# A change to a kernel

A Trainium2 kernel in raw Bass. Each change is traced through the code before it is run; then its result is given, and at the end why.

## The inputs

From the reference program:

~~~python
kernel_name = 'mk_xattn_ffn_d1_seqx_r4_0aba3b'
~~~

The reference program's inputs, by name, type and shape:

~~~text
x: float32 [32, 128, 256]
ctx_1024: float32 [32, 128, 256]
L0_xattn_Wq: float32 [256, 256]
L0_xattn_bq: float32 [256]
L0_xattn_Wk: float32 [256, 256]
L0_xattn_bk: float32 [256]
L0_xattn_Wv: float32 [256, 256]
L0_xattn_bv: float32 [256]
L0_xattn_Wd: float32 [256, 256]
L0_xattn_bd: float32 [256]
L0_ffn_w_red: float32 [256, 16]
L0_ffn_wg: float32 [8, 16]
L0_ffn_W1: float32 [8, 256, 512]
L0_ffn_b1: float32 [8, 512]
L0_ffn_W2: float32 [8, 512, 256]
L0_ffn_b2: float32 [8, 256]
~~~

## The kernel

This version passes the check below. Parts that the changes do not touch are left out, as marked.

~~~python
import concourse.bass as bass
from concourse import mybir
from contextlib import ExitStack
P = 128
C = 256
NH = 16
HD = C // NH
NT = 32
NTOK = NT * P
NE = 8
HID = 512
NG = 16
KC = C // P
# ... lines 14 to 25 left out
NB = P // NH
NC_ = NB // 2
NG_ = NH
# ... lines 29 to 36 left out
R1 = 20
NH1 = R1 // 2
S1 = (R1 * P - NE * (P - 1)) // P + 1
S2 = NS - S1
# ... lines 41 to 44 left out
MIX_AT = NS - 3 - MIX
FAR = 64.0 * P
ROUND = 1.5 * 2.0 ** 23 * P
LAST = NT + 9
FIRST = NT + 2
HOLD = NT - CR
ROUTE = R1 + 7
SLOTS_AT = {t: (t - FIRST,) for t in range(FIRST, LAST + 1)}
NEXT = LAST + 1 - FIRST
MATRIX_AT = (21, 23, 25, 27, 27, 29, 29, 31, 31, 32, 32, 33, 33, 33, 34, 34)
# ... lines 55 to 61 stand in the diff
ROWS_FIRST = 2
DOUBLE = 3
TAKEN_BY_SCALAR = (6, 7, 8, 9, 10, 11)
SCORES_AT = NEXT + 1
# ... lines 66 to 73 stand in the diff
        "scaled score st0 va0 va1 ve rs oh cnt rv selr selp selk invmm texp idg ids ig isc yo yb "
        "oh_a cnt_a cnt_r rv_a selr_a selp_a selk_a invmm_a texp_a idg_a taken_a "
        "gat0 gat1 gat2 gat3 gat4 gat5 xg sca0 sca1 sca2 sca3 w1s w1a gT gsum rsc up hid htr second gtr gel down").split()
def live(t):
    return 0 <= t < NT
def slotted(s):
    return 0 <= s < NS
def mixed(s):
    return MIX_AT <= s < MIX_AT + MIX
def column(s):
    return s if s < MIX_AT else s + NS - MIX_AT - MIX if mixed(s) else s - MIX
def units(s):
    return [S1 + WHOLE + 2 * (s - MIX_AT) + h for h in range(2)] if mixed(s) else [column(s)]
def build(nc, x, xc, wkvT, wqT, wdT, Wd, bkvq, bd, bd_col, w_redT, wgT_in, wg, W1b, W2, b2, out):
    f32, bf16, i32 = mybir.dt.float32, mybir.dt.bfloat16, mybir.dt.int32
    ALU, ACT, AX = mybir.AluOpType, mybir.ActivationFunctionType, mybir.AxisListType.X
    qkv_scr = nc.dram_tensor("qkv_scr", [NT // 2, P, NH, 2, W3], f32, kind="Internal").ap()
    row_scr = nc.dram_tensor("row_scr", [NTOK, ROW], f32, kind="Internal").ap()
    es = ExitStack()
    with es:
        def sb(name, shape, dt=f32):
            return es.enter_context(nc.sbuf_tensor(name, shape, dt))
        S = {n: es.enter_context(nc.semaphore(n)) for n in SEMS}
# ... lines 97 to 108 left out
        mask4 = sb("mask4", [P, NC_])
# ... lines 110 to 112 left out
        io_e = sb("io_e", [P, NT, NE])
        io_m = sb("io_m", [P, NE, NT])
# ... lines 115 to 122 left out
        seg_a = sb("seg_a", [P, NE, R1])
# ... lines 124 to 127 left out
        qkv = [sb(f"qkv{k}", [P, NH, 2, W3]) for k in range(2)]
        ql = [sb(f"ql{k}", [P, NH, 2, W3]) for k in range(2)]
        pad = sb("pad", [P, 3, 4 * C])
        x0 = sb("x0", [P, 2 * NH * P])[:, :]
        kx = x0[:, 0:2 * NG_ * NC_ * HD].rearrange("p (k n) -> p k n", k=2)
        cp = [sb(f"cp{k}", [P, KC, P]) for k in range(2)]
        ax = sb("ax", [P, NG_ * NC_ * HD])
        a2 = [sb(f"a2{k}", [P, C]) for k in range(2)]
        mx = sb("mx", [P, NH])
        sm = sb("sm", [P, NH])
        rsm = sb("rsm", [P, NH])
        oT = sb("oT", [P, KC, P])
# ... lines 140 to 146 left out
        glog = sb("glog", [P, NT, NE])
# ... lines 148 to 150 left out
        bT, bQ, bKV, bO, bY, bA, bL, bX = (bank(n) for n in ("bT", "bQ", "bKV", "bO", "bY", "bA", "bL", "bX"))
        lg = bL[:, 0:C].rearrange("p (g j) -> p g j", g=NH)
# ... lines 153 to 169 left out
        oh = sb("oh", [P, NT, NE], bf16)
        idg = sb("idg", [P, NSP], i32)
        ids = sb("ids", [P, NSP], i32)
        texp = sb("texp", [P, S1 + UNITS], i32)
        ohe = oh[:, :, :].rearrange("p n e -> p e n")
        ohe_a = oh[:, 0:R1, :].rearrange("p n e -> p e n")
# ... lines 176 to 183 left out
        selk_a = [r0[:, 1536 + 320 * k:1856 + 320 * k].bitcast(bf16)[:, 0:3 * S1 * NH1]
                  .rearrange("p (w k n) -> p w k n", w=3, k=S1) for k in range(2)]
        key_a, top_a, inc_a, gtm_a = early(2176, R1, NE), early(2368, R1), early(2400, NE, R1), early(2592, NE, R1)
        pre_a = early(2176, NE, R1)
        full, finc, fexc, pinc, pexc = (early(2784 + 8 * k, NE) for k in range(5))
        exc_a, slot_a, lim_a = early(2824, NE, R1), early(3016, NE, R1), early(3208, NE, R1)
        pos_a, rnd_a = early(3400, R1), early(3432, R1)
        posr_a, posk_a = (early(3568 + 16 * k, 16).bitcast(bf16)[:, 0:R1] for k in range(2))
        tcmp_a, tsum_a, inv2_a = early(3600, S1, NE), early(3744, S1), early(3768, S1)
# ... lines 193 to 196 left out
        key, top, inc, gtm = late(0, NT - R1, NE), late(96, NT - R1), late(128, NE, NT), late(384, NE, NT)
        rest, texc, shift, over, rank, delta, unit = (late(640 + 8 * k, NE) for k in range(7))
        both, inc2 = late(2240, 2 * NE), late(2256, 2 * NE)
        til, odd, tinc, oinc = both[:, 0:NE], both[:, NE:2 * NE], inc2[:, 0:NE], inc2[:, NE:2 * NE]
        last8, far = late(2272, NE), late(2280, R1)
# ... lines 202 to 222 left out
        def spread(in_):
            return in_.unsqueeze(2).broadcast_to((P, NG_, NC_, HD))
        def quarter(t):
            return t.rearrange("p (g c i) -> p g c i", g=NG_, c=NC_)
        mask_k = mask4[:, :].unsqueeze(1).unsqueeze(3).broadcast_to((P, NG_, NC_, HD))
        def sync_setup(eng):
            eng.dma_start(wT[:, :, 2 * C:3 * C], wqT).then_inc(S["ld_wq"], 16)
            eng.dma_start(wT[:, :, 0:2 * C], wkvT).then_inc(S["ld_wkv"], 16)
            eng.dma_start(bqkv[:, :, :].rearrange("p k c -> p (k c)"), bkvq.broadcast_to((P, 3 * C))
                          ).then_inc(S["ld_b"], 16)
        def sync_setup_output(eng):
            eng.dma_start(wst, Wd.rearrange("(a p) c -> p a c", p=P)).then_inc(S["ld_wo"], 16)
            eng.dma_start(wD[:, :, 0:C], wdT).then_inc(S["ld_wd"], 16)
            eng.dma_start(bdb[:, 0:C], bd.rearrange("(o n) -> o n", o=1).broadcast_to((P, C))).then_inc(S["ld_bd"], 16)
# ... lines 237 to 260 left out
        def sync_row(eng, g):
            if live(g):
# ... lines 263 to 269 left out
        def sync_attention(eng):
            sync_inputs(eng)
            for t in range(LAST + 2):
                p = t // 2
                if live(t) and t % 2 == 1:
# ... lines 275 to 280 left out
                if live(t) and t % 2 == 1:
# ... lines 282 to 285 left out
                    for h in range(2):
                        eng.dma_start(ql[p % 2][64 * h:64 * (h + 1), :, :, :],
                                      qkv_scr[p].rearrange("(h c g) x w d -> h x c g (w d)", h=2, c=NC_)[h]
                                      ).then_inc(S[f"ld_q{p % 2}"], 16)
                if not live(t) or t % 2 == 0:
                    sync_matrices(eng, t)
                m = t - B2_IN
                if 0 <= m < B2_PARTS:
# ... lines 294 to 296 left out
                    eng.dma_start(b2b[:, m * h:(m + 1) * h], b2.rearrange("e c -> (e c)").rearrange("(o n) -> o n", o=1)
                                  [:, m * h:(m + 1) * h].broadcast_to((P, h))).then_inc(S["ld_b2"], 16)
# ... lines 299 to 313 left out
        def pool_constants(eng):
# ... lines 315 to 320 left out
            eng.affine_select(out=tri[:, :], in_=tri[:, :], compare_op=ALU.is_gt, fill=-1.0, base=0,
# ... lines 322 to 325 left out
            eng.iota(io_e[:, :, :], [[0, NT], [-1, NE]], base=NE, channel_multiplier=0,
                     allow_small_or_imprecise_dtypes=True)
            eng.iota(io_m[:, :, :], [[0, NE], [P, NT]], base=0, channel_multiplier=0,
# ... lines 329 to 340 left out
        def pool_context(eng, a):
            if live(a):
# ... lines 343 to 348 left out
                for k in range(KC):
                    i_ = eng.tensor_copy(cp[a % 2][:, k, :].rearrange("p (e c h g) -> p e c h g", e=2, c=NC_, h=2),
                                         xcT[:, a % XC, KC + k, :].rearrange("p (h c e g) -> p e c h g", e=2, c=NC_, h=2))
                i_.then_inc(S["cp"], 1)
        def pool_expand(eng, t, z):
# ... lines 354 to 356 left out
            if z > 1:
                eng.wait_ge(S["qk"], z - 1)
            if z == 1:
                eng.wait_ge(S["gx"], 1)
            if 0 <= t - ROUTE - 1 < len(PIECES):
                done, count = PIECES[t - ROUTE - 1]
                eng.wait_ge(S[done], count)
            eng.tensor_tensor(quarter(kx[:, z % 2, :]), spread(ql[z // 2 % 2][:, :, z % 2, 0:HD]), mask_k,
                              ALU.mult).then_inc(S["kx"], 1)
# ... lines 366 to 372 stand in the diff
                if not live(z):
                    pool_context(eng, t + 1)
                if live(n) or live(d):
                    if live(n):
                        eng.wait_ge(S["va0"], n + 1)
                    if live(d):
                        eng.wait_ge(S["va1"], d + 1)
                    eng.tensor_scalar(ve[:, :], va[:, 1:3], EPS, None, ALU.add).then_inc(S["ve"], 1)
                    eng.wait_ge(S["ve"], t + 2)
                    eng.tensor_tensor(cat[d % CR][:, RS:RX + 1], ve[:, :], half2[:, :], ALU.pow).then_inc(S["rs"], 1)
                if live(d):
                    eng.wait_ge(S["rs"], t + 2)
                    eng.tensor_scalar(cat[d % CR][:, NB_:NB_ + 1], cat[d % CR][:, EXT - 1:EXT],
# ... lines 386 to 392 stand in the diff
                    pool_ffn(eng, 0)
                if live(v):
                    if v == 0:
                        eng.wait_ge(S["ld_bd"], 16)
                        eng.wait_ge(S["gxs"], 1)
                    eng.wait_ge(S["qad"], v + 1)
                    eng.tensor_tensor(xt[:, v % XR, :], xt[:, v % XR, :], bdb[:, :], ALU.add).then_inc(S["xb"], 1)
                if live(w):
                    eng.wait_ge(S["gm"], w + 1)
                    eng.tensor_scalar(glog[:, w, :], cat[w % CR][:, C:C + NE], gm[:, :], None,
                                      ALU.add).then_inc(S["gsub"], 1)
# ... lines 404 to 406 left out
        def pool_ffn(eng, s):
            c = s - 4
            gathers = (s,) if s < DOUBLE else (s, s + 1) if s == DOUBLE else (s + 1,)
            if s + 1 != S1:
                for a in gathers:
                    pool_gather(eng, a)
            if slotted(c):
# ... lines 414 to 416 left out
                eng.tensor_copy(isc[k][:, :], (idg if c < S1 else ids)[:, column(c):column(c) + 1]).then_inc(S["isc"], 1)
# ... lines 418 to 423 left out
            if s + 1 == S1:
                pool_gather(eng, S1)
        def pool_gather(eng, a):
            if a == 0:
                eng.wait_ge(S["idg_a"], 1)
                for k in range(CR):
                    eng.wait_ge(S[f"st_r{k}"], len(range(k, R1, CR)) * 16)
            if a == S1:
# ... lines 432 to 435 left out
            if slotted(a):
# ... lines 437 to 444 left out
                eng.indirect_dma_start(gr[k], None, row_scr[0:R1 * P] if a < S1 else row_scr,
# ... lines 446 to 450 left out
        def vector_setup(eng):
            eng.memset(pad[:, :, :], 0.0).then_inc(S["pad0"], 1)
            eng.wait_ge(S["iotas"], 1)
            for wide, row, n in ((io_r, io_r1, P), (io_k, io_k1, NSP)):
                eng.tensor_copy(wide[:, :, :], row[:, :].unsqueeze(2).broadcast_to((P, n, NT // 2))
                                ).then_inc(S["wide"], 1)
            eng.wait_ge(S["ld_g"], 16)
            eng.tensor_tensor(wgs, wgb, wgb, ALU.mult).then_inc(S["gsq"], 1)
            eng.wait_ge(S["gsq"], 1)
            eng.tensor_reduce(nr2[:, :], wgs.rearrange("p (e g) -> p e g", e=NE), AX,
# ... lines 461 to 464 left out
            eng.tensor_tensor(wT[:, :, 2 * C:3 * C], wT[:, :, 2 * C:3 * C],
                              bX[:, 0:C].unsqueeze(1).broadcast_to((P, KC, C)), ALU.add).then_inc(S["wTq"], 1)
            eng.wait_ge(S["ld_gr"], 16)
            eng.tensor_reduce(wsum[:, :], wrT, AX, ALU.add, negate=True).then_inc(S["ctr0"], 1)
            eng.wait_ge(S["ctr0"], 1)
            eng.scalar_tensor_tensor(wrc[0:NG, :, :].rearrange("p a c -> p (a c)"), wsum[:, :].broadcast_to((NG, C)),
                                     1.0 / C, wrT, ALU.mult, ALU.add).then_inc(S["ctr"], 1)
            eng.wait_ge(S["ident"], 1)
            eng.tensor_reduce(mask4[:, :], ident[:, :].rearrange("p (x c) -> p c x", c=NC_), AX,
                              ALU.add).then_inc(S["mask4"], 1)
            eng.wait_ge(S["gpow"], 1)
            eng.wait_ge(S["gmm"], 1)
            eng.tensor_tensor(gate[:, :, 0:NE], bY[:, C:C + KC * NE].rearrange("p (a e) -> p a e", a=KC),
                              nri[:, :].unsqueeze(1).broadcast_to((P, KC, NE)), ALU.mult).then_inc(S["gate"], 1)
        def shared(s1):
            return s1 + 7 < STEADY
# ... lines 481 to 487 stand in the diff
            return sum(1 for s in range(s1 + 1) if blocks(s) > 0)
        def expand(eng, s1):
# ... lines 490 to 495 stand in the diff
                    eng.wait_ge(S["mask4"], 1)
                eng.tensor_tensor(quarter(ax[:, :])[:, :, b:, :],
                                  bA[:, 0:C].rearrange("p (g i) -> p g i", g=NG_).unsqueeze(2)
                                  .broadcast_to((P, NG_, NC_ - b, HD)),
                                  mask4[:, b:].unsqueeze(1).unsqueeze(3).broadcast_to((P, NG_, NC_ - b, HD)),
                                  ALU.mult).then_inc(S["axv"], 1)
        def normed(eng, s0):
            eng.wait_ge(S["exp"], s0 + 1)
            eng.tensor_reduce(sm[:, :].rearrange("p (r c) -> p r c", c=NC_),
                              pr.rearrange("p (r j c) -> p r c j", j=NH, c=NC_), AX, ALU.add).then_inc(S["sm"], 1)
# ... lines 506 to 510 left out
            eng.tensor_tensor(a2[s0 % 2][:, :].rearrange("p (r j c) -> p r j c", j=NH, c=NC_),
                              pr.rearrange("p (r j c) -> p r j c", j=NH, c=NC_),
                              rsm[:, :].rearrange("p (r c) -> p r c", c=NC_).unsqueeze(2)
                              .broadcast_to((P, NC_, NH, NC_)), ALU.mult).then_inc(S["norm"], 1)
# ... lines 515 to 536 left out
        def vector_q(eng, a):
            eng.wait_ge(S["qq"], a + 1)
            eng.wait_ge(S["rs"], a + 1)
            eng.scalar_tensor_tensor(record(a)[:, 1, :, :], bQ[:, 0:C].rearrange("p (x c) -> p x c", c=HD),
                                     cat[(a - 10) % CR][:, RX:RX + 1],
                                     bqkv[:, 2, :].rearrange("p (x c) -> p x c", c=HD), ALU.mult, ALU.add)
# ... lines 543 to 545 left out
        def vector_attention(eng):
            for t in range(LAST + 1):
# ... lines 548 to 557 left out
                    eng.wait_ge(S["gx"], 1)
                    eng.wait_ge(S["ld_bd"], 16)
                    eng.tensor_copy(bdb[:, C:EXT], bY[:, 304:304 + NL])
                    eng.tensor_copy(wD[:, :, C:EXT], bY[:, 320:320 + KC * NL].rearrange("p (a e) -> p a e", a=KC)
                                    ).then_inc(S["gxs"], 1)
                if live(s0):
                    eng.wait_ge(S["qk"], s0 + 1)
                    eng.tensor_reduce(mx[:, :], lg, AX, ALU.max).then_inc(S["mx"], 1)
                    eng.wait_ge(S["mx"], s0 + 1)
                    eng.tensor_tensor(lg, lg, mx[:, :].unsqueeze(2).broadcast_to((P, NH, NH)),
# ... lines 568 to 573 stand in the diff
                    eng.wait_ge(S["wd"], w + 1)
                    eng.wait_ge(S["xb"], w + 1)
                    if w >= CR:
                        eng.wait_ge(S[f"st_r{w % CR}"], w // CR * 16)
                    eng.tensor_tensor(cat[w % CR][:, 0:EXT], bY[:, 0:EXT], xt[:, w % XR, :],
                                      ALU.add).then_inc(S["x2"], 1)
                    eng.wait_ge(S["x2"], w + 1)
                    if w > 0:
                        eng.wait_ge(S["gsub"], w)
                    eng.tensor_reduce(gm[:, :], cat[w % CR][:, C:C + NE], AX, ALU.max,
# ... lines 584 to 597 stand in the diff
                    vector_early(eng, 1)
                if live(s0) and t >= STEADY:
                    normed(eng, s0)
                if t == NT + 8:
                    vector_late(eng, 0)
                for s in SLOTS_AT.get(t, ()):
                    if t > NT + 8:
                        vector_slot(eng, s)
                        continue
                    vector_weights(eng, s)
                    if live(s1 + 1) and t + 1 >= STEADY:
                        expand(eng, s1 + 1)
                    vector_turned(eng, s)
# ... lines 611 to 645 stand in the diff
                after(eng.tensor_tensor(lim_a, pinc.unsqueeze(2).broadcast_to((P, NE, R1)), slot_a, ALU.is_le))
                after(eng.scalar_tensor_tensor(slot_a, lim_a, FAR, slot_a, ALU.mult, ALU.add))
                after(eng.tensor_tensor(slot_a, slot_a, ohe_a, ALU.mult))
            if part == 4:
                after(eng.tensor_reduce(pos_a, slot_a.rearrange("p e n -> p n e"), AX, ALU.add))
# ... lines 651 to 656 stand in the diff
                eng.tensor_scalar(texp[:, 0:S1], tsum_a, float(NE - 1), None, ALU.min).then_inc(S["texp_a"], 1)
            if part in (5, 6):
                k = part - 5
                n = slice(k * NH1, (k + 1) * NH1)
                eng.tensor_tensor(selr_a[k], io_r[:, :, 0:NH1], posr_a[:, n].unsqueeze(1)
                                  .broadcast_to((P, P, NH1)), ALU.is_equal).then_inc(S["selr_a"], 1)
                after(eng.tensor_tensor(selk_a[k][:, 0, :, :], io_k[:, 0:S1, 0:NH1],
                                        posk_a[:, n].unsqueeze(1).broadcast_to((P, S1, NH1)), ALU.is_equal))
                eng.tensor_scalar(selk_a[k][:, 1, :, :], selk_a[k][:, 0, :, :], pid[:, :], None,
                                  ALU.mult).then_inc(S["selp_a"], 1)
# ... lines 667 to 674 stand in the diff
                after(eng.tensor_scalar(inv2_a, bKV[:, 0:S1], -float(P), None, ALU.add))
                eng.scalar_tensor_tensor(idg[:, 0:S1], bKV[:, S1:2 * S1], float(P), inv2_a, ALU.mult,
                                         ALU.add).then_inc(S["idg_a"], 1)
        def vector_late(eng, part):
            def after(i_):
                rv[0] += 1
                i_.then_inc(S["rv"], 1)
                eng.wait_ge(S["rv"], rv[0])
            if part == 0:
                eng.wait_ge(S["gsub"], NT)
                eng.wait_ge(S["pvo"], NT)
                eng.wait_ge(S["taken_a"], 1)
                after(eng.scalar_tensor_tensor(key, glog[:, R1:NT, :], 0.0, io_e[:, R1:NT, :], ALU.is_ge, ALU.mult))
                after(eng.tensor_reduce(top, key, AX, ALU.max))
                eng.tensor_scalar(far, pos_a, float(S1 * P), FAR, ALU.is_lt, ALU.mult)
                eng.tensor_tensor(oh[:, R1:NT, :], key, top.unsqueeze(2).broadcast_to((P, NT - R1, NE)),
                                  ALU.is_equal).then_inc(S["oh"], 1)
            if part == 1:
                eng.wait_ge(S["cnt"], 1)
                after(eng.tensor_tensor_scan(inc.rearrange("p e n -> p (e n)"),
                                             seg[:, :, :].rearrange("p e n -> p (e n)"),
                                             bA[:, 0:NT * NE], 0.0, ALU.mult, ALU.add))
                after(eng.tensor_tensor(rest, inc[:, :, NT - 1], taken[:, :], ALU.subtract))
                after(eng.scalar_tensor_tensor(gtm, rest.unsqueeze(2).broadcast_to((P, NE, NT)), -float(HALF),
                                               io_m[:, :, :], ALU.add, ALU.is_gt))
            if part == 2:
                after(eng.tensor_reduce(til, gtm, AX, ALU.add))
                after(eng.scalar_tensor_tensor(odd, til, float(P), rest, ALU.mult, ALU.is_lt))
                after(eng.tensor_tensor_scan(inc2, one8[:, :], both, 0.0, ALU.mult, ALU.add))
            if part == 3:
                after(eng.tensor_tensor(texc, tinc, til, ALU.subtract))
                eng.tensor_scalar(over, oinc, -2.0 * MIX, 0.0, ALU.add, ALU.max)
                after(eng.scalar_tensor_tensor(shift, texc, float(P), taken[:, :], ALU.mult, ALU.subtract))
                eng.tensor_tensor(rank, over, oinc, ALU.add)
                after(eng.tensor_tensor(exc, shift.unsqueeze(2).broadcast_to((P, NE, NT)), inc, ALU.add))
                eng.scalar_tensor_tensor(rank, tinc, 2.0, rank, ALU.mult, ALU.add)
                after(eng.tensor_tensor(slot, bY[:, 0:NT * NE].rearrange("p (e n) -> p e n", e=NE), exc, ALU.add))
            if part == 4:
                after(eng.scalar_tensor_tensor(lim, tinc.unsqueeze(2).broadcast_to((P, NE, NT)), float(P), slot,
                                               ALU.mult, ALU.is_le))
                after(eng.tensor_scalar(delta, rank, -float(HALF), float(S2 * P), ALU.mult, ALU.add))
            if part == 5:
                after(eng.tensor_tensor(lim, lim, delta.unsqueeze(2).broadcast_to((P, NE, NT)), ALU.mult))
                after(eng.tensor_tensor(slot, slot, lim, ALU.add))
            if part == 6:
                after(eng.tensor_tensor(slot, slot, ohe, ALU.mult))
            if part == 7:
                after(eng.tensor_reduce(pos, slot.rearrange("p e n -> p n e"), AX, ALU.add))
                after(eng.tensor_tensor(pos[:, 0:R1], pos[:, 0:R1], far, ALU.add))
                after(eng.tensor_scalar(rnd, pos, (1.0 - P) / 2, ROUND, ALU.add, ALU.add))
                after(eng.tensor_scalar(posk, rnd, ROUND, None, ALU.subtract))
                after(eng.tensor_tensor(posr, pos, posk, ALU.subtract))
            if part in (8, 10):
                k = (part - 8) // 2
                n = slice(k * NH2, (k + 1) * NH2)
                after(eng.tensor_tensor(selk[k][:, 0, :, :], io_k[:, 0:S2P, :],
                                        posk[:, n].unsqueeze(1).broadcast_to((P, S2P, NH2)), ALU.is_equal))
                eng.tensor_scalar(selk[k][:, 1, :, :], selk[k][:, 0, :, :], pid[:, :], None,
                                  ALU.mult).then_inc(S["selp"], 1)
                eng.tensor_tensor(selk[k][:, 2, :, :], selk[k][:, 0, :, :],
                                  io_n[:, n].unsqueeze(1).broadcast_to((P, S2P, NH2)),
                                  ALU.mult).then_inc(S["selk"], 1)
            if part in (9, 11):
                k = (part - 9) // 2
                n = slice(k * NH2, (k + 1) * NH2)
                eng.tensor_tensor(selr[k], io_r[:, :, :], posr[:, n].unsqueeze(1).broadcast_to((P, P, NH2)),
                                  ALU.is_equal).then_inc(S["selr"], 1)
            if part == 12:
                eng.wait_ge(S["invmm"], 1)
                after(eng.tensor_scalar(inv2, bO[:, 0:S2], -float(P), None, ALU.add))
                after(eng.scalar_tensor_tensor(inv, bO[:, S2P:S2P + S2], float(P), inv2, ALU.mult, ALU.add))
                eng.tensor_scalar(idg[:, S1:NS], inv, 0.0, None, ALU.max).then_inc(S["idg"], 1)
                after(eng.tensor_scalar(emp, bO[:, S2P:S2P + S2], 0.0, float(NTOK + P), ALU.is_equal, ALU.mult))
                eng.tensor_tensor(ids[:, S1:NS], emp, inv, ALU.add).then_inc(S["ids"], 1)
            if part == 13:
                eng.scalar_tensor_tensor(unit, tinc, float(P), delta, ALU.mult, ALU.add)
                eng.tensor_tensor(last8, io_e[:, 0, :], odd, ALU.mult)
                after(eng.scalar_tensor_tensor(tcmp, tinc.unsqueeze(1).broadcast_to((P, UNITS, NE)), float(P),
                                               io_u[:, :].unsqueeze(2).broadcast_to((P, UNITS, NE)),
                                               ALU.mult, ALU.is_le))
                after(eng.tensor_tensor(here, unit.unsqueeze(1).broadcast_to((P, UNITS, NE)),
                                        io_u[:, :].unsqueeze(2).broadcast_to((P, UNITS, NE)), ALU.is_equal))
                after(eng.tensor_tensor(here, here, last8.unsqueeze(1).broadcast_to((P, UNITS, NE)), ALU.mult))
                after(eng.tensor_tensor(tcmp, tcmp, here, ALU.subtract))
                after(eng.tensor_reduce(tsum, tcmp, AX, ALU.add))
                eng.tensor_scalar(texp[:, S1:S1 + UNITS], tsum, float(NE - 1), None, ALU.min).then_inc(S["texp"], 1)
        def vector_slot(eng, s):
            vector_weights(eng, s)
            for part in LATE_UP.get(s, ()):
                vector_late(eng, part)
            vector_turned(eng, s)
            vector_hidden(eng, s)
            for part in LATE_TURNED.get(s, ()):
                vector_late(eng, part)
# ... lines 769 to 771 left out
        def vector_weights(eng, s):
            n = s - 1
            if n == 0:
                eng.wait_ge(S["texp_a"], 1)
                eng.wait_ge(S["ld_w1"], 16 * NE)
            if n == S1:
                eng.wait_ge(S["texp"], 1)
            if slotted(n):
# ... lines 780 to 785 left out
                eng.tensor_scalar(w1s[n % 2], w1f[:, bass.ds(ex * W1W, W1W)], 1.0, None,
                                  ALU.mult).then_inc(S["w1s"], 1)
# ... lines 788 to 800 left out
        def vector_down(eng, s):
# ... lines 802 to 804 left out
            if slotted(b):
                k = b % YR
                eng.tensor_reduce(gsum[b % 2], gr[b % RB][:, C:C + NE], AX, ALU.add).then_inc(S["gsum"], 1)
# ... lines 808 to 810 left out
                for h, eb in enumerate(held_v[b]):
                    n = slice(HALF * h, HALF * (h + 1)) if mixed(b) else slice(0, P)
# ... lines 813 to 818 left out
                eng.scalar_tensor_tensor(yo[k], yb[b % 2], rsc[b % 2], gr[b % RB][:, 0:C],
                                         ALU.mult, ALU.add).then_inc(S["yo"], 1)
# ... lines 821 to 824 left out
        def scalar_attention(eng):
            eng.dma_start(wgb, wg.rearrange("e g -> (e g)").rearrange("(o n) -> o n", o=1)
                          .broadcast_to((P, NE * NG))).then_inc(S["ld_g"], 16)
            eng.dma_start(xcT[:, 0, :, :], xc[0][:, 0, :, :]).then_inc(S["ld_cc"], 16)
            eng.dma_start(xt[:, 0, 0:C], x[0][:, 0, :]).then_inc(S["ld_xx"], 16)
            eng.dma_start(wrT, w_redT).then_inc(S["ld_gr"], 16)
            with nc.allow_non_contiguous_dma("wg transposed, 128 elements"):
                eng.dma_start(wgT[:, :], wgT_in).then_inc(S["ld_gt"], 16)
            eng.wait_ge(S["filled"], 2)
            eng.activation(warm[:, 0:1], half[:, :], ACT.Exp)
            eng.dma_start(xcT[:, 1, :, :], xc[0][:, 1, :, :]).then_inc(S["ld_c0"], 16)
# ... lines 836 to 844 stand in the diff
                    if s0 > 0:
                        eng.wait_ge(S["norm"], s0)
# ... lines 847 to 855 stand in the diff
                        scalar_ffn(eng, s)
                for s in SLOTS_AT.get(t, ()):
# ... lines 858 to 875 stand in the diff
                    if t != FIRST + 2:
                        scalar_ffn(eng, s)
        def scalar_scores(eng):
            eng.wait_ge(S["scaled"], CR)
# ... lines 880 to 885 stand in the diff
                eng.wait_ge(S["pvo"], z - 2)
            if z == 0:
                eng.wait_ge(S["pad0"], 1)
            for h in range(2):
                n = slice(64 * h, 64 * (h + 1))
                i_ = eng.activation(pad[n, z % 3, :].rearrange("p (k g h d) -> p k g h d", k=2, g=NG_, h=2)
                                    [:, :, :, h, :], ql[z // 2 % 2][n, :, z % 2, HD:W3]
                                    .rearrange("p g (k d) -> p k g d", k=2), ACT.Copy)
            i_.then_inc(S["pad"], 1)
        def scalar_row(eng, t, d):
            eng.wait_ge(S["rs"], t + 2)
            r = cat[d % CR][:, RS:RS + 1]
            eng.wait_ge(S["gsub"], d + 1)
            if d < HOLD:
                eng.activation(cat[d % CR][:, C:C + NE], glog[:, d, :], ACT.Exp, scale=r).then_inc(S["score"], 1)
            else:
# ... lines 902 to 908 stand in the diff
            else:
                eng.wait_ge(S["mask4"], 1)
            for b in range(blocks(s1)):
                i_ = eng.activation(quarter(ax[:, :])[:, :, b, :], bA[:, 0:C].rearrange("p (g i) -> p g i", g=NG_),
                                    ACT.Copy, scale=mask4[:, b:b + 1])
            i_.then_inc(S["axs"], 1)
        def scalar_rows(eng, s):
            n = s - 1
            if slotted(n):
# ... lines 918 to 923 left out
        def scalar_second(eng, s):
            j, half = (s - SECOND_AT) // 2, (s - SECOND_AT) % 2
            if 0 <= j < MIX:
# ... lines 927 to 931 left out
                if half == 0:
                    e0 = eng.value_load(texp[0:1, u[0]:u[0] + 1], min_val=0, max_val=NE - 1)
                    eng.activation(first_bias[j], w1f[:, bass.ds(e0 * W1W + KC * HID, KH)], ACT.Copy)
                e1 = eng.value_load(texp[0:1, u[1]:u[1] + 1], min_val=0, max_val=NE - 1)
                if half == 0:
                    eng.activation(second1[j], w1f[:, bass.ds(e1 * W1W, W1W)], ACT.Copy)
                else:
                    eng.activation(second2[j], w2[:, bass.ds(e1 * (KH * C), KH * C)], ACT.Copy).then_inc(S["second"], 1)
        def scalar_weights(eng, s):
            n = s - 1
            if n in TAKEN_BY_SCALAR:
                ex = eng.value_load(texp[0:1, n:n + 1], min_val=0, max_val=NE - 1)
                eng.wait_ge(S["gel"], n - 1)
                eng.activation(w1s[n % 2], w1f[:, bass.ds(ex * W1W, W1W)], ACT.Copy).then_inc(S["w1a"], 1)
        def scalar_ffn(eng, s):
            a = s - 2
            if slotted(a):
# ... lines 949 to 951 left out
                if mixed(a):
                    j = a - MIX_AT
                    eng.wait_ge(S["htr"], j + 1)
                    for k in range(KH):
                        for h, b1 in enumerate((first_bias[j], second1[j][:, KC * HID:W1W])):
                            n = slice(HALF * h, HALF * (h + 1))
                            i_ = eng.activation(hT[a % 2][:, k, n], bA[:, k * P + HALF * h:k * P + HALF * (h + 1)],
# ... lines 959 to 965 left out
        def fill(eng, n, bank_=bX):
            for _ in range(n):
                eng.transpose(bank_[:, 0:P], ident[:, :], ident[:, :])
        def tensor_setup(eng):
# ... lines 970 to 972 left out
            fill(eng, 4, bA)
# ... lines 974 to 998 left out
        def logits(eng, out_, stat, moving):
            for q in range(2):
                for m in range(KC):
                    for r in range(4):
                        g = 8 * q + 4 * m + r
                        i_ = eng.matmul(out_[32 * r:32 * (r + 1), m * P:(m + 1) * P]
                                        .rearrange("p (c q j) -> p c q j", c=NC_, q=2)[:, :, q, :],
# ... lines 1006 to 1018 left out
        def tensor_attention(eng):
            for t in range(LAST + 1):
# ... lines 1021 to 1023 left out
                if live(s0):
# ... lines 1025 to 1029 left out
                if t == ROUTE + 2:
                    eng.wait_ge(S["cnt_r"], 1)
                if live(s1) and t < STEADY:
                    tensor_turn(eng, t, s1)
                if t == FIRST + 2:
                    fill(eng, FILLS_ROWS, bT)
                    tensor_rows(eng, 1)
                if live(w):
                    if w > 0:
                        eng.wait_ge(S["x2"], w)
                    else:
# ... lines 1041 to 1046 stand in the diff
                if live(a) and t >= 8:
                    tensor_project(eng, a)
                if t == ROUTE + 7:
                    tensor_inverse_a(eng)
                fill(eng, FILLS.get(t, 0), bT)
                if live(s1):
                    eng.wait_ge(S["axv"], by_vector(s1))
                    eng.wait_ge(S["axs"], by_scalar(s1))
                if t == ROUTE + 1:
                    eng.wait_ge(S["x2"], w + 1)
                    tensor_counts_a(eng)
                if live(s1):
                    if s1 > 0:
                        eng.wait_ge(S["oT"], s1)
                    values(eng, bO, pad[:, s1 % 3, 2 * C:4 * C], ax[:, :]).then_inc(S["pvo"], 1)
                slots = SLOTS_AT.get(t, ())
                for s in slots:
                    tensor_up(eng, s)
                    if live(s1 + 1) and t + 1 >= STEADY:
# ... lines 1066 to 1074 left out
                if t < 7:
                    fill(eng, 3, bA)
# ... lines 1077 to 1090 left out
        def tensor_turn(eng, t, s1):
            eng.wait_ge(S["norm"], s1 + 1)
            if s1 > 0:
                eng.wait_ge(S["axv"], by_vector(s1 - 1))
                eng.wait_ge(S["axs"], by_scalar(s1 - 1))
            for k in range(KC):
                i_ = eng.transpose(bA[:, k * P:(k + 1) * P], a2[s1 % 2][:, k * P:(k + 1) * P], ident[:, :])
            i_.then_inc(S["tr_a"], 1)
        def tensor_gate(eng):
            eng.wait_ge(S["ld_bc"], 16)
            eng.wait_ge(S["ld_wo"], 16)
            for k in range(KC):
                eng.matmul(bY[:, 304:304 + NL], bdm[:, k, :], gate[:, k, :], start=(k == 0), stop=(k == KC - 1))
            for c in range(KC):
                for k in range(KC):
                    i_ = eng.matmul(bY[:, 320 + c * NL:320 + (c + 1) * NL], wst[:, k, c * P:(c + 1) * P], gate[:, k, :],
# ... lines 1107 to 1113 stand in the diff
        def tensor_inverse_a(eng):
            eng.wait_ge(S["kvad"], NT)
            for n in range(R1):
                k = n // NH1
                if n % NH1 == 0:
                    eng.wait_ge(S["selk_a"], k + 1)
                i_ = eng.matmul(bKV[:, 0:2 * S1], selr_a[k][:, :, n % NH1],
                                selk_a[k][:, 1:3, :, n % NH1].rearrange("p w k -> p (w k)"),
                                start=(n == 0), stop=(n == R1 - 1))
            i_.then_inc(S["invmm_a"], 1)
        def tensor_counts(eng):
            eng.wait_ge(S["oh"], 1)
            eng.wait_ge(S["x2"], NT)
            eng.wait_ge(S["axv"], by_vector(NT - 1))
            eng.wait_ge(S["axs"], by_scalar(NT - 1))
            eng.matmul(bY[:, 0:NT * NE], tri[:, :], ohe, start=True, stop=True)
            eng.matmul(bA[:, 0:NT * NE], ones[:, :], ohe, start=True, stop=True).then_inc(S["cnt"], 1)
        def tensor_inverse(eng, lo, hi):
            if lo == 0:
                eng.wait_ge(S["oT"], NT)
            for n in range(lo, hi):
# ... lines 1135 to 1138 left out
                i_ = eng.matmul(bO[:, 0:2 * S2P], selr[k][:, :, n % NH2],
# ... lines 1140 to 1184 left out
        def tensor_hidden(eng, s):
            a = s - 2
            if mixed(a):
                eng.wait_ge(S["hid"], a - MIX_AT + 1)
                eng.wait_ge(S["gel"], a)
                for k in range(KH):
                    i_ = eng.transpose(bA[:, k * P:(k + 1) * P], w1s[a % 2][:, k * P:(k + 1) * P], ident[:, :])
                i_.then_inc(S["htr"], 1)
        def tensor_down(eng, s):
            b = s - 3
            if b == 0:
                eng.wait_ge(S["texp_a"], 1)
                eng.wait_ge(S["ld_w2"], 16 * NE)
            if b == S1:
# ... lines 1199 to 1222 left out
        rv_a, rv, held_v, held_t = [0], [0], {}, {}
# ... lines 1224 to 1269 left out
def laid_out(inputs, np):
    def blocks(w, n):
        return w.reshape(n, P, -1).transpose(1, 0, 2)
    i = {k.replace("L0_xattn_", "").replace("L0_ffn_", ""): np.asarray(v) for k, v in inputs.items()}
    x, ctx = i["x"], i["ctx_1024"]
    def by_channel(w):
        return w.reshape(-1, NH, HD).transpose(0, 2, 1).reshape(-1, C)
    xc = np.stack((x.reshape(NT, P, KC, P), ctx.reshape(NT, P, KC, P)), 2).transpose(0, 4, 2, 3, 1)
    Wd = i["Wd"].reshape(C, 2, KC, 4, HD).transpose(0, 2, 3, 1, 4).reshape(C, C)
    return {
        "x": x.reshape(NT // 2, 2, P, C).transpose(0, 2, 1, 3),
        "xc": xc.reshape(NT // 2, 2, P, 4, P).transpose(0, 2, 1, 3, 4),
        "wkvT": np.concatenate((blocks(by_channel(i["Wk"].T), KC), blocks(i["Wv"].T, KC)), 2),
        "wqT": blocks(by_channel(i["Wq"].T), KC),
        "wdT": blocks(Wd.T, KC),
# ... lines 1285 to 1287 left out
        "bd_col": np.broadcast_to(i["bd"].reshape(KC, P).T[:, :, None], (P, KC, P)),
# ... lines 1289 to 1310 left out
~~~

## The check

Each version is built for the chip and then run in the instruction-level simulator with its race detector on. The run must end, and the outputs must be finite and agree with the reference within bounds. A version can fail by a data race, a semaphore race, a deadlock, NaN or inf, wrong values, a read of memory that it has not written, or a refusal by the build. The simulator fills memory that was never written with NaN and refuses most reads of bytes that still belong to an earlier tile.

## Change 1, to the kernel above

~~~diff
--- before.py
+++ after.py
@@ -55,7 +55,7 @@
 B2_IN = 35
 B2_PARTS = 2
 STEADY = FIRST + 2
-FILLS = {7: 16, 32: 6, 33: 6, 35: 6}
+FILLS = {7: 10, 32: 4, 33: 4, 35: 4}
 FILLS_ROWS = 8
 SECOND_AT = NEXT + 6
 INVERSE_IN = (NEXT + 3, NEXT + 4)
@@ -66,8 +66,15 @@
 LATE_UP = {NEXT - 1: (1,), NEXT: (3,), NEXT + 1: (5,), NEXT + 2: (7,), NEXT + 3: (9,), NEXT + 4: (11,)}
 LATE_TURNED = {NEXT - 1: (2,), NEXT: (4,), NEXT + 1: (6,), NEXT + 2: (8,), NEXT + 3: (10,), NEXT + 5: (13,)}
 BLOCKS_STEADY, BLOCKS_ROUTING, BLOCKS_DRAIN = 3, 4, 2
+TURNED_FIRST = (7, *range(NT, STEADY))
+OUTPUT_FIRST = range(NT, STEADY)
 SELR = NH2 + 2
-PIECES = (("gsub", R1), ("rv_a", 5), ("rv_a", 10), ("rv_a", 13), ("texp_a", 1), ("selk_a", 1), ("taken_a", 1))
+GROUP = 4
+GROUPS = R1 // GROUP
+GROUP_AT = {min(GROUP * g + 13, ROUTE + 1): g for g in range(GROUPS)}
+SCANNED = 2 * GROUPS + 1
+RV_COUNTS = SCANNED + 2
+PIECES = (("gsub", R1), ("rv_a", RV_COUNTS), ("rv_a", RV_COUNTS + 5), ("rv_a", RV_COUNTS + 8))
 SEMS = ("ld_xx ld_cc ld_x0 ld_x1 ld_x2 ld_c0 ld_c1 st_q0 st_q1 ld_q0 ld_q1 st_r0 st_r1 st_r2 st_r3 st_r4 ld_wq ld_wkv ld_wd ld_wo ld_g ld_gr ld_gt ld_b ld_bd "
         "ld_bc ld_w1 ld_w2 ld_b2 filled ident iotas const cp mask4 pad0 nmax gpow ctr0 ctr gmm gate gx gxs "
         "wqs wTq gsq nr2 wide qq kv kvad qad xb kx pad qk mx lsub exp sm rsm norm tr_a axv axs pvo oT wd x2 nb gm gsub "
@@ -366,7 +373,7 @@
         def pool_attention(eng):
             for t in range(-1, LAST + 1):
                 n, v, w, d, z = t + 1, t - 2, t - 8, t - 9, t - 5
-                if live(z) and t >= NT:
+                if t >= FIRST and live(z):
                     pool_expand(eng, t, z)
                 if t == -1:
                     pool_norm(eng)
@@ -386,7 +393,7 @@
                                       cat[d % CR][:, RS:RS + 1], C ** 0.5, ALU.mult, ALU.mult).then_inc(S["nb"], 1)
                 if t == 0:
                     pool_constants(eng)
-                if live(z) and t < NT:
+                if live(z) and t < FIRST:
                     pool_expand(eng, t, z)
                     pool_context(eng, t + 1)
                 if t == FIRST:
@@ -481,7 +488,7 @@
         def blocks(s1):
             if not shared(s1):
                 return 0
-            return BLOCKS_DRAIN if s1 + 7 >= FIRST else BLOCKS_ROUTING if s1 + 7 >= ROUTE else BLOCKS_STEADY
+            return BLOCKS_DRAIN if s1 + 7 >= FIRST else BLOCKS_ROUTING if s1 + 7 >= ROUTE or s1 == 0 else BLOCKS_STEADY
         def by_vector(s1):
             return sum(1 for s in range(s1 + 1) if blocks(s) < NC_)
         def by_scalar(s1):
@@ -490,6 +497,8 @@
             b = blocks(s1)
             if b < NC_:
                 eng.wait_ge(S["tr_a"], s1 + 1)
+                if 0 < b and s1 + 7 in TURNED_FIRST:
+                    eng.wait_ge(S["axs"], by_scalar(s1))
                 if s1 > 0:
                     eng.wait_ge(S["pvo"], s1)
                 else:
@@ -568,6 +577,8 @@
                                       ALU.subtract).then_inc(S["lsub"], 1)
                 if live(s1) and t < STEADY:
                     expand(eng, s1)
+                if t == ROUTE + 7:
+                    vector_early(eng, 7)
                 if live(s0) and t <= ROUTE:
                     normed(eng, s0)
                 if live(w):
@@ -584,14 +595,16 @@
                                       negate=True).then_inc(S["gm"], 1)
                 if live(s0) and ROUTE < t < STEADY:
                     normed(eng, s0)
-                if t == ROUTE + 1:
-                    vector_early(eng, 0)
+                if t in GROUP_AT:
+                    vector_choice(eng, GROUP_AT[t])
                 if live(a) and t >= 7:
                     vector_kv(eng, a)
                     if live(a + 2):
                         vector_stats(eng, a + 2)
-                if ROUTE + 1 < t <= ROUTE + 7:
+                if ROUTE + 1 < t < ROUTE + 7:
                     vector_early(eng, t - ROUTE)
+                if t == ROUTE + 7:
+                    vector_early(eng, 8)
                 if live(a) and t >= 7:
                     vector_q(eng, a)
                 if t == ROUTE + 1:
@@ -611,35 +624,39 @@
                     vector_down(eng, s)
         def record(a):
             return qkv[a // 2 % 2][:, :, a % 2, :].rearrange("p x (w c) -> p w x c", c=HD)
-        def vector_early(eng, part):
+        def routed(eng):
             def after(i_):
                 rv_a[0] += 1
                 i_.then_inc(S["rv_a"], 1)
                 eng.wait_ge(S["rv_a"], rv_a[0])
-            if part == 0:
+            return after
+        def vector_choice(eng, g):
+            after = routed(eng)
+            n = slice(GROUP * g, GROUP * (g + 1))
+            if g == 0:
                 eng.wait_ge(S["const"], 1)
                 eng.wait_ge(S["wide"], 2)
-                eng.wait_ge(S["gsub"], R1)
-                after(eng.scalar_tensor_tensor(key_a, glog[:, 0:R1, :], 0.0, io_e[:, 0:R1, :], ALU.is_ge, ALU.mult))
-                after(eng.tensor_reduce(top_a, key_a, AX, ALU.max))
-                eng.tensor_tensor(oh[:, 0:R1, :], key_a, top_a.unsqueeze(2).broadcast_to((P, R1, NE)),
-                                  ALU.is_equal).then_inc(S["oh_a"], 1)
+            eng.wait_ge(S["gsub"], GROUP * (g + 1))
+            after(eng.scalar_tensor_tensor(key_a[:, n, :], glog[:, n, :], 0.0, io_e[:, n, :], ALU.is_ge, ALU.mult))
+            after(eng.tensor_reduce(top_a[:, n], key_a[:, n, :], AX, ALU.max))
+            eng.tensor_tensor(oh[:, n, :], key_a[:, n, :], top_a[:, n].unsqueeze(2).broadcast_to((P, GROUP, NE)),
+                              ALU.is_equal).then_inc(S["oh_a"], 1)
+        def vector_early(eng, part):
+            after = routed(eng)
             if part == 1:
                 eng.wait_ge(S["cnt_a"], 1)
+                eng.tensor_copy(pre_a, bA[:, C:C + NE * R1].rearrange("p (e n) -> p e n", e=NE)
+                                ).then_inc(S["cnt_r"], 1)
                 after(eng.tensor_tensor_scan(inc_a.rearrange("p e n -> p (e n)"),
                                              seg_a[:, :, :].rearrange("p e n -> p (e n)"),
                                              bY[:, EXT:EXT + NE * R1], 0.0, ALU.mult, ALU.add))
-                eng.tensor_copy(pre_a, bA[:, C:C + NE * R1].rearrange("p (e n) -> p e n", e=NE)
-                                ).then_inc(S["cnt_r"], 1)
-                after(eng.scalar_tensor_tensor(gtm_a, inc_a[:, :, R1 - 1:R1].broadcast_to((P, NE, R1)), 1.0 - P,
-                                               io_m[:, :, 0:R1], ALU.add, ALU.is_gt))
-                after(eng.tensor_reduce(full, gtm_a, AX, ALU.add))
+                after(eng.tensor_scalar(fexc, inc_a[:, :, R1 - 1], (1.0 - P) / 2, ROUND, ALU.add, ALU.add))
+                after(eng.tensor_scalar(full, fexc, ROUND, None, ALU.subtract))
             if part == 2:
                 after(eng.tensor_tensor_scan(finc, one8[:, 0:NE], full, 0.0, ALU.mult, ALU.add))
                 after(eng.tensor_tensor(fexc, finc, full, ALU.subtract))
-                after(eng.tensor_scalar(pinc, finc, float(P), float(S1 * P), ALU.mult, ALU.min))
-                after(eng.scalar_tensor_tensor(exc_a, fexc.unsqueeze(2).broadcast_to((P, NE, R1)), float(P), inc_a,
-                                               ALU.mult, ALU.add))
+                after(eng.tensor_scalar(pinc, finc, float(S1 * P), None, ALU.min))
+                after(eng.tensor_tensor(exc_a, fexc.unsqueeze(2).broadcast_to((P, NE, R1)), inc_a, ALU.add))
                 eng.wait_ge(S["cnt_r"], 1)
                 after(eng.tensor_tensor(slot_a, pre_a, exc_a, ALU.add))
             if part == 3:
@@ -651,6 +668,7 @@
                 after(eng.tensor_scalar(rnd_a, pos_a, (1.0 - P) / 2, ROUND, ALU.add, ALU.add))
                 after(eng.tensor_scalar(posk_a, rnd_a, ROUND, None, ALU.subtract))
                 after(eng.tensor_tensor(posr_a, pos_a, posk_a, ALU.subtract))
+            if part == 8:
                 after(eng.tensor_tensor(tcmp_a, pinc.unsqueeze(1).broadcast_to((P, S1, NE)),
                                         io_k[:, 0:S1, 0:1].broadcast_to((P, S1, NE)), ALU.is_le))
                 after(eng.tensor_reduce(tsum_a, tcmp_a, AX, ALU.add))
@@ -667,8 +685,7 @@
                 eng.tensor_tensor(selk_a[k][:, 2, :, :], selk_a[k][:, 0, :, :],
                                   io_n[:, n].unsqueeze(1).broadcast_to((P, S1, NH1)),
                                   ALU.mult).then_inc(S["selk_a"], 1)
-            if part == 6:
-                after(eng.tensor_scalar(pexc, fexc, float(P), float(S1 * P), ALU.mult, ALU.min))
+                after(eng.tensor_scalar(pexc, fexc, float(S1 * P), None, ALU.min))
                 eng.tensor_tensor(taken[:, :], pinc, pexc, ALU.subtract).then_inc(S["taken_a"], 1)
             if part == 7:
                 eng.wait_ge(S["invmm_a"], 1)
@@ -836,9 +853,7 @@
             eng.dma_start(xt[:, 1, 0:C], x[0][:, 1, :]).then_inc(S["ld_x0"], 16)
             for t in range(LAST + 1):
                 a, z, s0, s1, w, d = t, t - 5, t - 6, t - 7, t - 8, t - 9
-                if live(z) and t >= NT:
-                    scalar_pad(eng, z)
-                if live(s1) and shared(s1) and NT <= t < FIRST:
+                if live(s1) and t in TURNED_FIRST:
                     scalar_expand(eng, s1)
                 if live(s0):
                     eng.wait_ge(S["lsub"], s0 + 1)
@@ -847,9 +862,9 @@
                     eng.activation(pr.rearrange("p (m e j c) -> p m c e j", m=KC, e=2, j=NH),
                                    bL[:, 0:C].rearrange("p (m c e j) -> p m c e j", m=KC, c=NC_, e=2),
                                    ACT.Exp, scale=HD ** -0.5).then_inc(S["exp"], 1)
-                if live(s1) and shared(s1) and not NT <= t < FIRST:
+                if live(s1) and shared(s1) and t not in TURNED_FIRST:
                     scalar_expand(eng, s1)
-                if live(z) and t < NT:
+                if live(z):
                     scalar_pad(eng, z)
                 if t == FIRST + 3:
                     for s in SLOTS_AT[FIRST + 2]:
@@ -858,18 +873,15 @@
                     if s >= ROWS_FIRST:
                         scalar_rows(eng, s)
                         scalar_weights(eng, s)
+                if live(s1) and t in OUTPUT_FIRST:
+                    scalar_output(eng, s1)
                 if live(w):
                     eng.wait_ge(S["gm"], w + 1)
                     moments(eng, w)
                 if live(d):
                     scalar_row(eng, t, d)
-                if live(s1):
-                    eng.wait_ge(S["pvo"], s1 + 1)
-                    if s1 > 0:
-                        eng.wait_ge(S["wd"], s1)
-                    eng.activation(oT[:, :, :].rearrange("p m (i b) -> p m i b", i=NH),
-                                   bO[:, 0:C].rearrange("p (m b i) -> p m i b", m=KC, i=NH),
-                                   ACT.Copy).then_inc(S["oT"], 1)
+                if live(s1) and t not in OUTPUT_FIRST:
+                    scalar_output(eng, s1)
                 for s in SLOTS_AT.get(t, ()):
                     if s < ROWS_FIRST:
                         scalar_rows(eng, s)
@@ -880,6 +892,13 @@
             for d in range(HOLD, NT):
                 eng.activation(cat[d % CR][:, C:C + NE], gsc[:, d - HOLD, :], ACT.Exp).then_inc(S["score"], 1)
                 eng.wait_ge(S["score"], d + 1)
+        def scalar_output(eng, s1):
+            eng.wait_ge(S["pvo"], s1 + 1)
+            if s1 > 0:
+                eng.wait_ge(S["wd"], s1)
+            eng.activation(oT[:, :, :].rearrange("p m (i b) -> p m i b", i=NH),
+                           bO[:, 0:C].rearrange("p (m b i) -> p m i b", m=KC, i=NH),
+                           ACT.Copy).then_inc(S["oT"], 1)
         def scalar_pad(eng, z):
             eng.wait_ge(S[f"ld_q{z // 2 % 2}"], (z // 4 + 1) * 32)
             if z > 2:
@@ -902,7 +921,7 @@
                 eng.activation(gsc[:, d - HOLD, :], glog[:, d, :], ACT.Copy, scale=r).then_inc(S["scaled"], 1)
         def scalar_expand(eng, s1):
             eng.wait_ge(S["tr_a"], s1 + 1)
-            if blocks(s1) < NC_:
+            if blocks(s1) < NC_ and s1 + 7 not in TURNED_FIRST:
                 eng.wait_ge(S["axv"], by_vector(s1))
             if s1 > 0:
                 eng.wait_ge(S["pvo"], s1)
@@ -1041,6 +1060,8 @@
                         eng.wait_ge(S["gxs"], 1)
                         eng.wait_ge(S["ld_wd"], 16)
                     eng.wait_ge(S["oT"], w + 1)
+                    if t == ROUTE + 2:
+                        eng.wait_ge(S["rv_a"], SCANNED)
                     for k in range(KC):
                         i_ = eng.matmul(bY[:, 0:EXT], oT[:, k, :], wD[:, k, :], start=(k == 0), stop=(k == KC - 1))
                     i_.then_inc(S["wd"], 1)
@@ -1107,7 +1128,7 @@
                                     start=(k == 0), stop=(k == KC - 1))
             i_.then_inc(S["gx"], 1)
         def tensor_counts_a(eng):
-            eng.wait_ge(S["oh_a"], 1)
+            eng.wait_ge(S["oh_a"], GROUPS)
             eng.wait_ge(S["const"], 1)
             eng.matmul(bA[:, C:C + NE * R1], tri[:, :], ohe_a, start=True, stop=True)
             eng.matmul(bY[:, EXT:EXT + NE * R1], ones[:, :], ohe_a, start=True, stop=True).then_inc(S["cnt_a"], 1)
~~~

### Trace

1. Hunks in order.
 - `FILLS`: fewer dummy transposes into `bT`.
 - Constants: `TURNED_FIRST`, `OUTPUT_FIRST`, `GROUP*`, `SCANNED`, `RV_COUNTS`, and `PIECES` cut to four entries.
 - Pool: `pool_expand` at t=32, 33 moves behind the row work.
 - `blocks(0)` goes from 3 to 4.
 - `expand`: new wait on `axs`.
 - Vector: part 7 moves earlier at t=34, `vector_choice` replaces part 0, and part 8 is new.
 - Routing: `rv_a` counts, `full`/`fexc`/`pinc`/`pexc` in units of 128, the copy of `bA` before the scan of `bY`, and the guard `if part == 6:` gone.
 - Scalar: pad later, expand earlier in `TURNED_FIRST`, output earlier at t=32 to 35.
 - `scalar_expand`: the `axv` wait is dropped there.
 - Tensor: wait `rv_a >= SCANNED` at t=29, and `oh_a >= GROUPS`.

2. Numbers: ROUTE=27, FIRST=34, STEADY=36, R1=20, S1=1544//128+1=13, NC_=4. `GROUPS`=5, and `GROUP_AT`={13:0, 17:1, 21:2, 25:3, 28:4}. Vector parts: 1 at t=28, 2 to 6 at t=29 to 33, 7 then 8 at t=34.

3. `rv_a` counts. Each choice has two `after` calls, so five groups give 10. The scan makes 11 = `SCANNED`; `fexc` and `full` make 13 = `RV_COUNTS`. Part 2 adds five (18 = +5) and part 3 adds three (21 = +8). All constants match.
 Pool waits for 20 `gsub` at t=28 (its own work through t=27), then 13, 18 and 21 at t=29, 30 and 31. Those come from vector t=28, 29 and 30. No cycle closes, because those vector trips need only pool work from earlier trips.

4. `vector_choice`. Group 0 at t=13 waits `gsub >= 4`; pool has issued w=4 by t=12. Group 4 at t=28 waits for 20, issued at t=27. `const` and `wide` are waited at g=0 and cover later groups. Each slice of `key_a` and `top_a` is waited through `rv_a` before its reader. `oh` slices are disjoint and tensor waits `oh_a >= 5`.
 `pre_a` overlays `key_a` at column 2176. The copy waits `cnt_a`, which follows the matmul that waited all five `oh_a`, so the last read of `key_a` is done. Columns 2176 to 2388 of `r0` are now written from t=13; what else lies in `r0` then is in left-out lines.

5. Part 1 order. Does `cnt_r` still protect `bY`? Formerly the scan of `bY` finished before the copy. Now `cnt_r` covers only the copy from `bA`. The turn at t=29 writes `bA` behind `cnt_r`. The write `bY[:, 0:EXT]` at t=29 now has `eng.wait_ge(S["rv_a"], SCANNED)`, the scan's own increment. The PSUM collision that the Trainium skill describes per bank and quadrant is thereby excluded for both banks.

6. Arithmetic. ROUND=1.5·2^30 has spacing 128. `inc - 63.5` with inc=128q+r, r in 0..127, lies within 63.5 of 128q, so `full`=128·floor(inc/128). The old value was the count of m with inc-127 > 128m, which is floor(inc/128). Dropping the factor P in `pinc`, `exc_a` and `pexc` matches. `fexc` serves as scratch, is read behind `after`, and is rewritten in part 2.

7. The removed guard. The `pexc` and `taken` lines sit at the indent of the body of `if part in (5, 6):`, so they run twice and `taken_a` reaches 2. Is that a fault? `pinc` and `fexc` do not change after part 2, so both writes give the same value. Between the two rounds, part 6 waits on an `after` issued behind the first `taken`. The later readers are vector instructions past many `rv_a` waits in parts 7 and 8, issued after the second write. The Vector queue is strict FIFO, and those waits are on later instructions of that queue. The printed `taken_a` wait is for 1, on the same engine. The extra `rv_a` counts come after 21, the largest count waited elsewhere. Redundant, not wrong.

8. Part 7 at t=34, before `live(w)`. It waits `invmm_a`. Tensor first does logits 28, turn 27 (`norm` 28, vector t=33) and wd for w=26 (`x2 >= 26`, vector t=33; `oT >= 27`, scalar t=33). Then the inverse waits `selk_a` 2 (vector t=33). Nothing there needs vector t=34 beyond what precedes part 7. Pool's `pool_ffn(0)` waits `idg_a`, and vector needs nothing from pool after that point before part 7.
 Part 8 writes `texp[:, 0:13]` before slot 1 at t=35, where `vector_weights` waits `texp_a`; tensor waits it at b=0. `tcmp_a` (3600 to 3703), `tsum_a` and `inv2_a` do not overlap.

9. Expansion. At s1=0, blocks=4: scalar does all, vector none, and `by_vector(0)`=0. Tensor then has `wait_ge(axv, 0)`, trivially met by the initial value. Scalar at t=7 waits `tr_a` 1 and `mask4`; tensor's turn 0 needs `norm` 1 from t=6, so placing it before exp 1 makes no cycle. Vector's `mask4` wait for s1=0 is now skipped. Its first expand, s1=1, waits `pvo >= 1`, which follows `axs` from scalar, which waited `mask4`: ordered.
 For t=8 to 26 (blocks 3) vector reads `bA` first and scalar waits `axv`. For t=27 to 33 vector does nothing. At t=34 and 35 blocks=2: scalar reads first, and vector waits `axs >= by_scalar(s1)`. Exactly one direction is waited, so there is neither a collision nor a cycle. `expand(29)` at t=35 has b=0 and skips the wait. Turns wait both counts.

10. Scalar reorder. Pad z at t is needed by logits at t+1, and its `pvo >= z-2` comes from tensor at t-1. Exp at t needs `lsub`, issued by vector before its expand wait. Output s1 at t=32 to 35 waits `pvo` s1+1, which needs wd at t (`x2` from t-1) and `ax`. Neither needs moments of trip t. `wd >= s1` is issued by tensor before `values`. No cycle.

11. Pool at t=32, 33. `pool_expand` follows the `rs` work, which needs `va1` d+1, from scalar at t-1. That is the placement already used below 32, so the `ql` reload sees the same kind of dependence. `pool_context(33)` and `pool_context(34)` are empty by `live`. The fill cut touches no waited count.

12. Weighing. The riskiest new access is the scan of `bY` after `cnt_r` has been given; the `SCANNED` wait closes it. Next is the vector's read of `bA` beside scalar at t=34 and 35, closed by the `axs` wait. The duplicated `taken` is harmless on the printed lines. The remaining doubt is what shares `r0` at t=13 and after `idg_a`, in unseen lines. The forecast is a pass.

Verdict before the run: it passes the check (chance of passing: 82 in 100).

### Result

The version passed the check.

## Why change 1 passed

A near version failed with a data race:

~~~text
PsumBankConflict: PSUM bank conflict (core 0): PE WRITE(bY) and the earlier DVE READ(bY) both use PSUM bank 4, partitions 0-31, and nothing orders them: the earlier instruction is DVE instruction #355 and engine PE is only synchronized with DVE instructions through #354.
Prior Instruction I-2470 : DVE TensorScalarPtr out=[dt.float32@r0_set+2400:[[3800, 128], [1, 160]]] in=[dt.float32@seg_a_set:[[160, 128], [1, 160]], 0, dt.float32@bY_set+265:[[512, 128], [1, 160]]] op0=AluOpType.mult reverse0=False op1=AluOpType.add reverse1=False apply_transpose=False is_tensor_scalar_addr=False is_scalar_tensor_tensor=True is_tensor_tensor_scan=True negate_second_output=False  update:S[rv_a]++1
[cut]
~~~

From that version to this one:

~~~diff
--- before.py
+++ after.py
@@ -73,5 +73,6 @@
 GROUPS = R1 // GROUP
 GROUP_AT = {min(GROUP * g + 13, ROUTE + 1): g for g in range(GROUPS)}
-RV_COUNTS = 2 * GROUPS + 3
+SCANNED = 2 * GROUPS + 1
+RV_COUNTS = SCANNED + 2
 PIECES = (("gsub", R1), ("rv_a", RV_COUNTS), ("rv_a", RV_COUNTS + 5), ("rv_a", RV_COUNTS + 8))
 SEMS = ("ld_xx ld_cc ld_x0 ld_x1 ld_x2 ld_c0 ld_c1 st_q0 st_q1 ld_q0 ld_q1 st_r0 st_r1 st_r2 st_r3 st_r4 ld_wq ld_wkv ld_wd ld_wo ld_g ld_gr ld_gt ld_b ld_bd "
@@ -1060,4 +1061,6 @@
                         eng.wait_ge(S["ld_wd"], 16)
                     eng.wait_ge(S["oT"], w + 1)
+                    if t == ROUTE + 2:
+                        eng.wait_ge(S["rv_a"], SCANNED)
                     for k in range(KC):
                         i_ = eng.matmul(bY[:, 0:EXT], oT[:, k, :], wD[:, k, :], start=(k == 0), stop=(k == KC - 1))
~~~

The riskiest place is part 1 of `vector_early`. The change issues the copy that raises `cnt_r` before the scan that reads `bY[:, EXT:EXT + NE * R1]`. In the kernel before the change the scan came first, and its `after` waited for it, so the tensor queue's `eng.wait_ge(S["cnt_r"], 1)` covered both reads. Now it covers only the copy from `bA`. The wd matmul at t = ROUTE + 2 = 29 writes `bY[:, 0:EXT]`: other columns, same bank.

`eng.wait_ge(S["rv_a"], SCANNED)` keeps it right. Five groups give ten increments and the scan gives the eleventh, and `SCANNED` = 2·5 + 1 = 11.

The near version lacked that wait. Its message names the pair: a PE write of `bY` against DVE instruction #355, the scan `I-2470` that updates `rv_a`, with PE synchronized only through #354, likely the copy. `RV_COUNTS` is 13 in both versions, so the wait is the only working difference.

The deciding rule is in the message and the Trainium skill's PSUM page: accesses by two engines to one bank and quadrant need an order even at disjoint columns. By that page an overlap on a chip would raise `PSUM_COLLISION`; the near version on a chip was not run.

The trace in hindsight. The forecast was right. Step 5 decided it: it saw that `cnt_r` no longer covers the scan of `bY`, and closed the gap with the `SCANNED` wait, whose 11 step 3 had counted. The near version's message confirms that very pair. Steps 4 and 12 left open what else lies in `r0` from t=13, which rests on left-out lines; the pass settles that for the simulator only. The doubled `taken` write of step 7 is in the passing version and drew no complaint.

To carry over. When a change reorders two reads on one engine and a semaphore on one of them releases a PSUM bank, check that every read of that bank is still covered by what the writer waits for, even where the columns are disjoint.
